# A change to a kernel

A Trainium2 kernel in raw Bass. Each change is traced through the code before it is run; then its result is given, and at the end why.

## The kernel

This version passes the check below. Parts that the changes do not touch are left out, as marked.

~~~python
from contextlib import ExitStack
import math
import numpy as np
import concourse.bass as bass
from concourse import mybir
ALU = mybir.AluOpType
ACT = mybir.ActivationFunctionType
F32 = mybir.dt.float32
F32R = mybir.dt.float32r
I32 = mybir.dt.int32
AX = mybir.AxisListType
P = 128
BATCH, SEQ = 2, 1024
TOKENS = BATCH * SEQ
TILES = TOKENS // P
TB = SEQ // P
BANK = 512
CHUNKS = TOKENS // BANK
CB = SEQ // BANK
HEADS, SUBHEADS, DQ, DV = 8, 16, 8, 16
# ... lines 21 to 25 left out
QUAD = 32
GJ = P // QUAD
GB = SUBHEADS // GJ
GROUPS = BATCH * GB
PROD_ROWS = 3 * DQ
MAX_ROW = PROD_ROWS
ZONES, TOP_K, FF, ROUTER = 8, 3, 512, 32
FC = FF // P
PICKS = TOP_K * BATCH
UZ = CB * FC
# ... lines 36 to 39 left out
ROT_BUFS = 6
WARM_UP = 30
STEPS = SEQ // BANK * TB
ALL_STEPS = GROUPS * STEPS
# ... lines 44 to 57 stand in the diff
C_ID, C_E0, C_E1, C_SEL, C_TRI, C_PLACE, C_ZONE, C_ONE, C_K1, C_END = 0, 128, 192, 256, 512, 576, 600, 624, 752, 753
RING, B_PV = (4, 5, 7), 6
def lead_slots(n):
    return [divmod(x, GJ) for x in range(GJ + n * LEAD_BANKS, GJ + (n + 1) * LEAD_BANKS)]
def lead_ring(t, k):
    if t >= LEAD:
        return RING
    if t == 0:
        return (0, 1)
# ... lines 67 to 83 stand in the diff
        bank = min(ring, key=lambda b: last.get(b, -1))
        before.append(last.get(bank))
        last[bank] = len(banks)
        banks.append(bank)
        if user == (0, GJ - 1):
            last.clear()
    return slots, banks, before
SLOT_OF, SLOT_BANK, SLOT_BEFORE = ring_tables()
assert len(SLOT_BANK) == SLOTS
# ... lines 93 to 99 stand in the diff
O_BANK = (1, 2, 3, B_PV)
PROJ = ((0, 0), (1, 0), (1, 1), (0, 1), (0, 2), (0, 3), (1, 2), (1, 3))
PROJ_BANK = ((4, 5), (6, 0), (1, 4), (5, 6), (4, 5), (4, 5))
STRIP_BANK = (0, 0, 7, 1)
V_BANK = (2, 3, 2, 3)
ADD_AT, LOW_AT = (3, 4), (6, 8)
def proj_bank(k):
    return PROJ_BANK[k // 2][k % 2] if k < EARLY else SLOT_BANK[SLOT_OF["project", k]]
# ... lines 108 to 114 stand in the diff
    with ExitStack() as ctx:
        def sem(name):
            return ctx.enter_context(nc.semaphore(name))
        ps = ctx.enter_context(nc.psum_tensor("ps", [P, 8, BANK], F32))
        base = (nc.sbuf_base + 31) // 32 * 32
        ctx.enter_context(nc.sbuf_tensor("arena", [P, ARENA // 4], F32))
        def region(start, *parts):
            at, made = start, []
            for name, shape, dt in parts:
                made.append(nc.alloc_sbuf_tensor_at(name, shape, dt, offset=base + at))
                at += (4 * math.prod(shape[1:]) + 31) // 32 * 32
            return made, at
        (X, cst, wo_in, identR, XN, V1, xnH, xnL, Q, K, lam_in, w1_in, b1_in, w2_in, b2_in, eps, stats, mv, rstd, shift,
         ss, sd, pooled, hid, rt, wbc, pick, lam_p, lam_e, lt, epsc, limit, lnt, comb, sel, part_max, neg_f, neg_max, max_turned, max_hl), r1 = region(
            0,
            ("X", [P, TILES, P], F32), ("cst", [P, C_END], F32), ("wo_in", [P, P], F32),
            ("identR", [P, P], F32R), ("XN", [P, TILES, P], F32),
            ("V", [P, GROUPS * TB * 2 * QUAD], F32),
            ("xnH", [P, TOKENS], F32R), ("xnL", [P, TOKENS], F32R),
            ("Q", [P, KQ_OWN, SEQ], F32R), ("K", [P, KQ_OWN, SEQ], F32R),
            ("lam_in", [DQ, 4], F32), ("w1_in", [P, ROUTER], F32), ("b1_in", [ROUTER, 1], F32),
            ("w2_in", [ROUTER, ZONES], F32), ("b2_in", [1, ZONES], F32), ("eps", [P, 1], F32),
            ("stats", [P, TILES, 6], F32), ("mv", [P, TILES, 2], F32), ("rstd", [P, TILES], F32), ("shift", [P, TILES], F32),
            ("ss", [P, CHUNKS, QUAD], F32), ("sd", [P, CHUNKS, QUAD], F32), ("pooled", [P, CHUNKS], F32), ("hid", [ROUTER, BATCH], F32), ("rt", [BATCH, 256], F32),
# ... lines 139 to 145 stand in the diff
            ("rope", [P, 2, BANK], F32))
        (ropeH, ropeL, w_in, wH, wL), r3 = region(
            r2, ("ropeH", [P, 2, SEQ], F32R), ("ropeL", [P, 2, SEQ], F32R),
            ("w_in", [P, 5, P], F32), ("wH", [P, 5, P], F32R), ("wL", [P, 5, P], F32R))
        (Vg,), r3b = region(r2, ("Vg", [P, 2, TB, 2, QUAD], F32))
        (wa_raw, wb_raw, waH, waL, wb_f, wbH, wbL, h, hH, hL, rot, vT), r4 = region(
# ... lines 152 to 154 left out
            ("h", [P, HF_BUFS, BANK], F32), ("hH", [P, H_BUFS, BANK], F32R), ("hL", [P, H_BUFS, BANK], F32R),
            ("rot", [P, ROT_BUFS, 2, BANK], F32), ("vT", [P, 2, BANK], F32))
        (E, A, AT, rsum, An, AnT, U), r4b = region(
            r3, ("E", [P, 2, GJ, BANK], F32), ("A", [P, 2, BANK], F32), ("AT", [P, 2, BANK], F32),
# ... lines 159 to 162 left out
        ident = cst[:, C_ID:C_ID + P]
# ... lines 164 to 166 left out
        Qs = [Q[:, i, :] for i in range(KQ_OWN)] + [xnH[:, b * SEQ:(b + 1) * SEQ] for b in range(BATCH)]
        Ks = [K[:, i, :] for i in range(KQ_OWN)] + [xnL[:, b * SEQ:(b + 1) * SEQ] for b in range(BATCH)]
        sq = [V1[:, k * BANK:(k + 1) * BANK] for k in range(2)]
        k_scr = nc.dram_tensor("k_scr", (GROUPS, P, SEQ), F32, kind="Internal").ap()
        q_scr = nc.dram_tensor("q_scr", (GROUPS, P, SEQ), F32, kind="Internal").ap()
        def products(th):
            return AT[:, th, :].rearrange("p (k c) -> p k c", c=QUAD)[:, :, 0:DV]
        x_in = [sem(f"x_in{b}") for b in range(BATCH)]
        c_in, w_arr, s_in, sel_in = sem("c_in"), sem("w_arr"), sem("s_in"), sem("sel_in")
        tab_in = [sem("tab_q"), sem("tab_k")]
        raw_in = [sem(f"raw_in{i}") for i in range(2)]
        scr_out = [sem(f"scr_out{n}") for n in range(2 * BATCH)]
        fill_out, qmax_in, out_done = sem("fill_out"), sem("qmax_in"), sem("out_done")
        kq_in = [sem(f"kq_in{i}") for i in range(KQ_BUFS)]
        sp_waited, pool_waited = sem("sp_waited"), sem("pool_waited")
        fills, fills2 = sem("fills"), sem("fills2")
        zeros_done, warm, mv_done, sd_done, shift_done, xn_done, xa_done = sem("zeros_done"), sem("warm"), sem("mv_done"), sem("sd_done"), sem("shift_done"), sem("xn_done"), sem("xa_done")
        xt_done, xh_done, xl_done, id_done = sem("xt_done"), sem("xh_done"), sem("xl_done"), sem("id_done")
        wh_done, w_split = sem("wh_done"), sem("w_split")
        proj_done, rot_done, rope_done, ropeh_done, ropel_done = (
            sem("proj_done"), sem("rot_done"), sem("rope_done"), sem("ropeh_done"), sem("ropel_done"))
        v_done, v_out = sem("v_done"), sem("v_out")
        vt_ps, vt_done = sem("vt_ps"), sem("vt_done")
        hid_ps, hid_sb, logit_ps, negl, expl, wsel, wb_ps, wbc_done = (
            sem("hid_ps"), sem("hid_sb"), sem("logit_ps"),
            sem("negl"), sem("expl"), sem("wsel"), sem("wb_ps"), sem("wbc_done"))
        pick_done = sem("pick_done")
        strip_ps, strip_out = sem("strip_ps"), sem("strip_out")
        sel_done = sem("sel_done")
        lam_prod, lam_ps, lam_exp, comb_done = sem("lam_prod"), sem("lam_ps"), sem("lam_exp"), sem("comb_done")
        dch = sem("dch")
        wah_done, wa_split, wb_done = sem("wah_done"), sem("wa_split"), sem("wb_done")
# ... lines 199 to 206 stand in the diff
            sem("at_done"), sem("rsum_done"), sem("u_free"))
# ... lines 208 to 213 stand in the diff
            for b in range(BATCH):
                sp.dma_start(X[:, b * TB:(b + 1) * TB, :],
                             x[b * SEQ:(b + 1) * SEQ, :].rearrange("(n p) d -> p n d", p=P)).then_inc(x_in[b], 16)
            for kind in range(2):
                sp.dma_start(tab[:, 2 * kind:2 * kind + 2, :], tables[:, 2 * kind:2 * kind + 2, :]).then_inc(tab_in[kind], 16)
            def fill_rows(scr, source):
                for half in range(2):
                    sp.dma_start(scr[half * GB:(half + 1) * GB].rearrange("g (j s r) t -> (g j) s r t", j=GJ, r=DQ)[:, 3],
# ... lines 222 to 226 left out
            def scratch(n):
# ... lines 228 to 230 left out
                for part, places in ((ropeH, ((0, 1), (0, 2))[kind]), (ropeL, ((2,), (1,))[kind])):
                    for s in places:
                        dst = (q_scr, k_scr)[kind][b * GB + g0:(b + 1) * GB].rearrange(
                            "g (j s r) t -> (g j) s r t", j=GJ, r=DQ)[:, s]
                        sp.dma_start(dst, part[g0 * GJ * DQ:, n % 2, :].bitcast(F32)).then_inc(scr_out[n], 16)
# ... lines 236 to 238 left out
            def raw_load(e, zone):
                sp.sem_inc(sp_waited, 1)
                sp.dma_start(wa_raw[:, e % 2, :], wa[zone]).then_inc(raw_in[e % 2], 16)
                sp.dma_start(wb_raw[:, e % 2, :], wb[zone]).then_inc(raw_in[e % 2], 16)
            def raw_next(e):
                sp.wait_ge(wa_split, e + 1)
                sp.sem_inc(sp_waited, 1)
                sp.wait_ge(wb_done, e + 1)
                raw_load(e + 2, zones[e + 2])
            def kq_load(i):
                sp.sem_inc(sp_waited, 1)
                sp.dma_start(Ks[i % KQ_BUFS].bitcast(F32), k_scr[i]).then_inc(kq_in[i % KQ_BUFS], 16)
# ... lines 251 to 273 stand in the diff
            raw_load(0, zones[0])
            zones += [picked(1)]
            raw_load(1, zones[1])
            scratch(1)
# ... lines 278 to 282 left out
            sp.sem_inc(sp_waited, 1)
            sp.wait_ge(scr_out[0], 48)
            sp.sem_inc(sp_waited, 1)
# ... lines 286 to 298 left out
            sp.sem_inc(sp_waited, 1)
            sp.wait_ge(scr_out[3], 48)
            sp.sem_inc(sp_waited, 1)
            sp.wait_ge(proj_done, PROJECTIONS)
            sp.sem_inc(sp_waited, 1)
            sp.wait_ge(g1_done, UNITS)
            kq_load(KQ_OWN + 1)
            for i, halves in zip(range(KQ_BUFS, GROUPS), ((4, 5), (6, 7), (8,))):
                for hx in halves:
                    max_rows(hx)
                sp.wait_ge(st_done[0], 2 * STEPS * (i - KQ_BUFS + 1))
# ... lines 310 to 317 stand in the diff
                             RES[:, c * FC:(c + 1) * FC, :]).then_inc(out_done, 16)
            sp.wait_ge(out_done, 16 * CHUNKS)
        @block.gpsimd
        def _(pool):
# ... lines 322 to 324 left out
            nc.gpsimd.tensor_tensor(wL[:], w_in[:], wH[:], ALU.subtract).then_inc(w_split, 1)
            def wa_zone(e):
                par = e % 2
                if e:
                    pool.wait_ge(raw_in[par], 32 * (e // 2 + 1))
                    if e >= 2:
                        pool.wait_ge(g1_done, UZ * (e - 1))
                        pool.sem_inc(pool_waited, 1)
                    nc.gpsimd.tensor_copy(waH[:, par, :], wa_raw[:, par, :]).then_inc(wah_done, 1)
                pool.wait_ge(wah_done, e + 1)
                nc.gpsimd.tensor_tensor(waL[:, par, :], wa_raw[:, par, :], waH[:, par, :],
                                        ALU.subtract).then_inc(wa_split, 1)
            def rope_add(m):
                if 2 * m < EARLY:
                    pool.wait_ge(rot_done, 2 * (m + 1))
                else:
                    pool.wait_ge(slot_read, SLOT_OF["project", 2 * m + 1] + 1)
                    pool.sem_inc(pool_waited, 1)
# ... lines 343 to 346 left out
            def rope_low(m):
# ... lines 348 to 350 left out
                if m >= 4 and c == 0:
                    pool.sem_inc(pool_waited, 1)
                    pool.wait_ge(scr_out[kind], 48)
                nc.gpsimd.tensor_tensor(ropeL[:, n % 2, c * BANK:(c + 1) * BANK], rope[:, m % 2, :],
                                        ropeH[:, n % 2, c * BANK:(c + 1) * BANK],
                                        ALU.subtract).then_inc(ropel_done, 1)
            def rope_high(m):
# ... lines 358 to 360 left out
                if c == 0:
                    pool.sem_inc(pool_waited, 1)
                    pool.wait_ge(scr_out[kind], 48)
                nc.gpsimd.tensor_copy(ropeH[:, kind, c * BANK:(c + 1) * BANK], rope[:, m % 2, :]).then_inc(ropeh_done, 1)
            def wb_zone_low(e):
                par = e % 2
                pool.wait_ge(wbh_done, e + 1)
                nc.gpsimd.tensor_tensor(wbL[:, par, :], wb_f[:, par, :], wbH[:, par, :], ALU.subtract).then_inc(wb_split, 1)
            def half_negate(hx):
                pool.wait_ge(neg_f_done, hx + 1)
                if hx >= 2:
                    pool.sem_inc(pool_waited, 1)
                    pool.wait_ge(turned, hx - 1)
                nc.gpsimd.tensor_copy(neg_max[:, hx % 2, 0:16], neg_f[:, hx % 2, :]).then_inc(neg_high, 1)
# ... lines 375 to 380 stand in the diff
                pool.wait_ge(hs_free, n + 1)
                nc.gpsimd.tensor_tensor(hL[:, n % H_BUFS, :], h[:, n % HF_BUFS, :], hH[:, n % H_BUFS, :],
                                        ALU.subtract).then_inc(hl_done, 1)
# ... lines 384 to 410 left out
            def v_group(i, par):
                pool.sem_inc(pool_waited, 1)
                nc.gpsimd.tensor_copy(Vg[:, par].rearrange("p a h d -> p (a h d)"),
                                      V1[:, bass.ts(i, TB * 2 * QUAD)]).then_inc(vg_done, 1)
# ... lines 415 to 417 left out
            pool.sem_inc(u_free, 2)
# ... lines 419 to 422 left out
            def shares_of_rows(a):
                th = a % 2
                pool.wait_ge(rsum_done, a + 1)
                nc.gpsimd.tensor_tensor(
                    U[:, bass.ts(a, HALF_U)].rearrange("p (k c) -> p k c", c=DV), products(th),
                    rsum[:, th, :].unsqueeze(2).broadcast_to([P, NB, DV]), ALU.mult).then_inc(u_free, 1)
                if th and a // 2 + 2 < GROUPS:
                    pool.wait_ge(e_free, 2 + STEPS * (a // 2 + 1))
# ... lines 431 to 438 stand in the diff
        def _(act):
            act.dma_start(cst[:], consts).then_inc(c_in, 16)
            act.dma_start(w_in[:], wqkv).then_inc(w_arr, 16)
            act.dma_start(h[0:QUAD, 0, :], strips).then_inc(sel_in, 16)
            for dst, src in ((w1_in, w1), (b1_in, b1), (w2_in, w2), (b2_in, b2), (lam_in, lam), (wo_in, wo)):
                act.dma_start(dst[:], src).then_inc(s_in, 16)
# ... lines 445 to 447 left out
            nc.scalar.activation(wH[:], w_in[:], ACT.Copy).then_inc(wh_done, 1)
# ... lines 449 to 461 left out
            def rope_high(m):
# ... lines 463 to 467 left out
                nc.scalar.activation(ropeH[:, n % 2, c * BANK:(c + 1) * BANK], rope[:, m % 2, :],
                                     ACT.Copy).then_inc(ropeh_done, 1)
            def strip_evacuate(m):
                kind, c = PROJ[m]
                act.wait_ge(strip_ps, m + 1)
                dst, src = (Qs, Ks)[kind][0][:, c * BANK:(c + 1) * BANK], ps[:, STRIP_BANK[m], :]
                if kind:
                    nc.scalar.activation(dst, src, ACT.Identity, bias=cst[:, C_K1:C_K1 + 1]).then_inc(strip_out, 1)
                else:
                    nc.scalar.activation(dst, src, ACT.Copy).then_inc(strip_out, 1)
            def values_turn(c):
# ... lines 479 to 481 left out
                nc.scalar.activation(vT[:, c % 2, :], ps[:, V_BANK[c], :], ACT.Copy).then_inc(vt_done, 1)
            def values_out(c):
                act.wait_ge(v_done, c + 1)
                for k in range(FC):
                    last = nc.scalar.activation(
# ... lines 487 to 535 left out
            def wb_zone_high(e):
                act.wait_ge(wb_done, e + 1)
                nc.scalar.activation(wbH[:, e % 2, :], wb_f[:, e % 2, :], ACT.Copy).then_inc(wbh_done, 1)
            def sums_copy(c):
                act.wait_ge(hs_free, H_BUFS + sum_steps(c))
                nc.scalar.activation(zT[:, c * BANK:(c + 1) * BANK], ps[:, c, :], ACT.Copy).then_inc(z_out, 1)
# ... lines 542 to 557 left out
            def exps(n, par, pairs=(0, 1)):
                for jj in pairs:
                    act.wait_ge(st_done[jj], 2 * n + 2)
                    act.wait_ge(e_free, n + 1)
                    nc.scalar.activation(
                        E[:, par, 2 * jj:2 * jj + 2, :].rearrange("p j t -> p (j t)"),
# ... lines 564 to 569 left out
            def roots(c, end):
                act.wait_ge(ss_done, end)
                nc.scalar.activation(sd[:, c:end, :], ss[:, c:end, :], ACT.Sqrt, scale=1.0 / DV,
                                     bias=epsc[:, 0:1]).then_inc(std_done, 1)
            def evacuate(a, th):
# ... lines 575 to 580 stand in the diff
            for s in range(ALL_STEPS):
                if s + 1 < ALL_STEPS:
# ... lines 583 to 589 stand in the diff
            roots(CHUNKS - 1, CHUNKS)
            for k, c in enumerate(TAIL_ORDER):
                act.wait_ge(o_ps, k + 1)
                nc.scalar.activation(RES[:, c * FC:(c + 1) * FC, :].rearrange("p n d -> p (n d)"), ps[:, O_BANK[c], :],
                                     ACT.Copy).then_inc(o_done, 1)
        @block.vector
        def _(dve):
# ... lines 597 to 602 left out
            def statistics(b):
                dve.wait_ge(x_in[b], 16)
                for n in range(b * TB, (b + 1) * TB):
                    last = nc.vector.bn_stats(stats[:, n, :], X[:, n, :])
# ... lines 607 to 610 left out
            def normal(b):
# ... lines 612 to 618 left out
                nc.vector.scalar_tensor_tensor(shift[:, b * TB:(b + 1) * TB], mv[:, b * TB:(b + 1) * TB, 0], -1.0, r,
                                               ALU.mult, ALU.mult).then_inc(shift_done, 1)
                for n in range(b * TB, b * TB + FC):
                    nc.vector.tensor_scalar(XN[:, n, :], X[:, n, :], mv[:, n, 0:1], rstd[:, n:n + 1],
                                            ALU.subtract, ALU.mult).then_inc(xn_done, 1)
            def xn_low(c):
                dve.wait_ge(xh_done, c + 1)
                nc.vector.tensor_tensor(xnL[:, c * BANK:(c + 1) * BANK], ps[:, c, :],
                                        xnH[:, c * BANK:(c + 1) * BANK], ALU.subtract).then_inc(xl_done, 1)
            def rotary(m, parts=(0, 1)):
                kind, c = PROJ[m]
                c = c % CB
                for r in parts:
# ... lines 632 to 637 left out
                    nc.vector.tensor_tensor(rot[:, m % ROT_BUFS, r, :], ps[:, proj_bank(k), :],
                                            tab[:, 2 * kind + r, c * BANK:(c + 1) * BANK],
                                            ALU.mult).then_inc(rot_done if k < EARLY else slot_read, 1)
            def reduce_slot(t, k):
                tile, sh, j = t // 2, t % 2, PLACE[k]
                dve.wait_ge(slot_made[j], t + 1)
                x = SLOT_OF[t, k]
                nc.vector.tensor_reduce(part_max[:, tile // FC % 2, j * FC + tile % FC, sh:sh + 1],
# ... lines 646 to 664 stand in the diff
                    dve.wait_ge(qmax_in, half_in(hx - 2))
                nc.vector.transpose(max_turned[:, hx % 2, :].bitcast(F32),
                                    neg_max[:, hx % 2, :].bitcast(F32)).then_inc(turned, 1)
            statistics(0)
# ... lines 669 to 676 left out
            nc.vector.tensor_tensor(lam_p[:], lam_in[:, 0:4:2], lam_in[:, 1:4:2], ALU.mult).then_inc(lam_prod, 1)
# ... lines 678 to 681 left out
            def wb_zone(e):
                par = e % 2
                dve.wait_ge(raw_in[par], 32 * (e // 2 + 1))
# ... lines 685 to 687 left out
                nc.vector.tensor_scalar(wb_f[:, par, :], wb_raw[:, par, :], w, None, ALU.mult).then_inc(wb_done, 1)
            dve.wait_ge(logit_ps, 1)
            nc.vector.tensor_reduce(rt[:, 0:1], ps[0:BATCH, 7, 16:16 + ZONES], AX.X, ALU.max,
                                    negate=True).then_inc(negl, 1)
# ... lines 692 to 721 left out
            nc.vector.tensor_scalar(rt[:, 48:48 + TOP_K], rt[:, 32:32 + TOP_K], rt[:, 4:5], None,
                                    ALU.mult).then_inc(wsel, 1)
# ... lines 724 to 735 left out
            def lambdas():
# ... lines 737 to 750 left out
                nc.vector.scalar_tensor_tensor(comb[:], cst[:, C_E1:C_E1 + 2 * QUAD], nlc, comb[:],
                                               ALU.mult, ALU.add).then_inc(comb_done, 1)
# ... lines 753 to 759 left out
            def query_rows(a, th, part):
                if part == 0:
                    dve.wait_ge(a_out, a + 1)
                if part < 2:
                    h = slice(part * BANK // 2, (part + 1) * BANK // 2)
                    nc.vector.transpose(AT[:, th, h], A[:, th, h]).then_inc(at_done, 1)
                else:
# ... lines 767 to 777 stand in the diff
                                        ALU.add).then_inc(ss_done, 1)
            def shares(c, end):
                last_one = int(end == CHUNKS)
                dve.wait_ge(std_done, last_one + 1)
                nc.vector.reciprocal(sd[:, c:end, :], sd[:, c:end, :]).then_inc(rcp_done, 1)
                dve.wait_ge(rcp_done, last_one + 1)
                nc.vector.scalar_tensor_tensor(sd[:, c:end, :], ss[:, c:end, :], limit[:, 0:1], sd[:, c:end, :],
                                               ALU.is_le, ALU.mult).then_inc(rms_done, 1)
                dve.wait_ge(rms_done, last_one + 1)
            def normalise(c, count):
                nc.vector.scalar_tensor_tensor(
                    An[:, c * FC:(c + 1) * FC, :].rearrange("p n (h v) -> p (n h) v", v=DV),
                    ps[:, HEADS_BANK[c], :].rearrange("p (n v) -> p n v", v=DV), 1.0 - LAMBDA_INIT,
                    sd[:, c, :].unsqueeze(2).broadcast_to([P, QUAD, DV]), ALU.mult, ALU.mult).then_inc(an_done, 1)
                dve.wait_ge(an_done, count)
                nc.vector.transpose(AnT[:, c * BANK:(c + 1) * BANK],
                                    An[:, c * FC:(c + 1) * FC, :].rearrange("p n d -> p (n d)")).then_inc(ant_done, 1)
            rotary(EARLY // 2 + 1, (0,))
            for s in range(ALL_STEPS):
                for t, k in max_slots(s):
                    reduce_slot(t, k)
                if s == 0:
                    rotary(EARLY // 2 + 1, (1,))
                if s >= TB and s % TB < 3:
# ... lines 802 to 814 stand in the diff
            square_sums(3)
            shares(CHUNKS - 1, CHUNKS)
            normalise(3, 3)
            normalise(2, 4)
        @block.tensor
        def _(pe):
            mm = nc.tensor.matmul
            def keep_warm(n):
                for _ in range(n):
                    mm(ps[:, 7, :], Q[:, 1, 0:P], Q[:, 1, 0:BANK], start=True, stop=True)
# ... lines 825 to 827 left out
            def turn(c):
                pe.wait_ge(xa_done if c % CB else xn_done, FC * (c // CB + 1))
                for k in range(FC):
                    last = nc.tensor.transpose(ps[:, c, k * P:(k + 1) * P], XN[:, c * FC + k, :], ident)
                last.then_inc(xt_done, 1)
# ... lines 833 to 863 left out
            def values(c):
# ... lines 865 to 867 left out
                t = slice(c * BANK, (c + 1) * BANK)
                three(ps[:, V_BANK[c], :], wH[:, 4, :], wL[:, 4, :], xnH[:, t], xnL[:, t], True, True).then_inc(vt_ps, 1)
            def values_turn(c):
                pe.wait_ge(vt_done, c + 1)
                for k in range(FC):
                    last = nc.tensor.transpose(ps[:, V_BANK[c], k * P:(k + 1) * P], vT[:, c % 2, k * P:(k + 1) * P], ident)
                last.then_inc(v_done, 1)
            def ring_free(x):
                if SLOT_BEFORE[x] is not None:
# ... lines 877 to 887 stand in the diff
                if g == 0:
                    if k == 0 and t in (0, 1, TB):
                        pe.wait_ge(strip_out, (2, 3, 4)[(0, 1, TB).index(t)])
                elif tile % TB == 0 and sh == 0 and k == 0:
                    pe.wait_ge(kq_in[g % KQ_BUFS], 32 * (g // KQ_BUFS + (1 if g % KQ_BUFS else 0)))
# ... lines 893 to 898 stand in the diff
            pe.wait_ge(w_split, 1)
            for k in range(4):
                project(k)
# ... lines 902 to 905 left out
            mm(ps[:, 7, 32:34], cst[0:DQ, C_ONE:C_ONE + P], lam_p[:], start=True, stop=True).then_inc(lam_ps, 1)
# ... lines 907 to 909 left out
            mm(ps[0:ROUTER, 7, 8:8 + BATCH], w1_in[:], pooled[:, 0:CHUNKS:CB], start=True, stop=False)
            mm(ps[0:ROUTER, 7, 8:8 + BATCH], w1_in[:], pooled[:, 1:CHUNKS:CB], start=False, stop=True).then_inc(hid_ps, 1)
# ... lines 912 to 926 left out
            for b in range(BATCH):
                last = mm(ps[:, 7, 64 + b * TOP_K:64 + (b + 1) * TOP_K], cst[0:BATCH, C_SEL + b * P:C_SEL + (b + 1) * P],
                          rt[:, 48:48 + TOP_K], start=True, stop=True)
            last.then_inc(wb_ps, 1)
# ... lines 931 to 951 left out
            def first(n):
                c, f, par = chunk(n), n % FC, n // UZ % 2
# ... lines 954 to 957 left out
            def second(n):
                f = n % FC
                end = n // UZ % TOP_K == TOP_K - 1 and f == FC - 1
                par, f = n // UZ % 2, slice(f * P, (f + 1) * P)
                mm(ps[:, chunk(n), :], wbH[:, par, f], hH[:, n % H_BUFS, :], start=False, stop=False, skip_group_check=True)
                mm(ps[:, chunk(n), :], wbL[:, par, f], hH[:, n % H_BUFS, :], start=False, stop=False, skip_group_check=True)
                mm(ps[:, chunk(n), :], wbH[:, par, f], hL[:, n % H_BUFS, :], start=False, stop=end,
                   skip_group_check=True).then_inc(hs_free, 1)
            pe.wait_ge(rot_done, 8)
            pe.wait_ge(wa_split, 1)
            pe.sem_inc(hs_free, H_BUFS)
# ... lines 969 to 971 left out
            pe.wait_ge(slot_read, GJ)
# ... lines 973 to 976 left out
            def heads_sum(c):
                b, th = c // CB, c % CB
                if c == 0:
                    pe.wait_ge(comb_done, 1)
# ... lines 981 to 987 stand in the diff
            def score(n, k):
                g, th, st, j = n // STEPS, n // TB % 2, n % TB, PLACE[k]
# ... lines 990 to 995 stand in the diff
                    j = PLACE[k]
                    last = mm(ps[QUAD * j:QUAD * (j + 1), B_PV, :], Vg[:, par, st, j // 2, :], E[:, s % 2, k, :],
                              start=(st == 0), stop=(st == TB - 1), skip_group_check=True)
                last.then_inc(e_free, 1)
            for n in range(UNITS):
# ... lines 1001 to 1003 left out
                for c in range(CB, CHUNKS):
                    if n == UZ * TOP_K + (c - CB) * FC:
                        pe.wait_ge(slot_read, last_lead_slot((c,)) + 1)
# ... lines 1007 to 1022 left out
                if n == UNITS - 1:
                    pe.wait_ge(qmax_in, half_in(0))
                    pe.wait_ge(slot_read, last_lead_slot((0, 1)) + 1)
                    pe.sem_inc(e_free, 2)
                    score(0, 0)
                    score(0, 1)
# ... lines 1029 to 1034 left out
            score(0, 2)
            score(0, 3)
            for s in range(ALL_STEPS):
                nxt = s + 1
                made = max_slots(s)
# ... lines 1040 to 1062 stand in the diff
                    pe.wait_ge(vg_done, s // STEPS + 1)
                if s == 0:
# ... lines 1065 to 1072 stand in the diff
                for k in range(FC):
                    mm(ps[:, O_BANK[c], k * P:(k + 1) * P], zT[:, (c * FC + k) * P:(c * FC + k + 1) * P], ident,
                       start=False, stop=False, skip_group_check=True)
            def product(c, count):
                pe.wait_ge(ant_done, count)
                for k in range(FC):
                    last = mm(ps[:, O_BANK[c], k * P:(k + 1) * P], AnT[:, (c * FC + k) * P:(c * FC + k + 1) * P],
                              wo_in[:], start=False, stop=k == FC - 1, skip_group_check=True)
                last.then_inc(o_ps, 1)
            pe.wait_ge(exp_done, 2 * ALL_STEPS)
            residual(0)
# ... lines 1084 to 1090 stand in the diff
def feature_order():
    e = np.arange(P).reshape(2, 2, 2, DV)
    return e.transpose(1, 2, 0, 3).reshape(P)
def shape_constants():
# ... lines 1095 to 1097 left out
    for j in range(GJ):
        for i in range(QUAD):
            c[QUAD * j + i, (C_E0 if j % 2 == 0 else C_E1) + (j // 2) * QUAD + i] = 1
# ... lines 1101 to 1153 left out
~~~

## The check

Each version is built for the chip and then run in the instruction-level simulator with its race detector on. The run must end, and the outputs must be finite and agree with the reference within bounds. A version can fail by a data race, a semaphore race, a deadlock, NaN or inf, wrong values, a read of memory that it has not written, or a refusal by the build. The simulator fills memory that was never written with NaN and refuses most reads of bytes that still belong to an earlier tile. The race detector takes semaphore waits and drains, with what follows from them, as order. Queue order serves between TensorE's matmuls and transposes, except in the row-tile case below; on another engine it does not order a compute instruction's write after an earlier compute instruction's read, whatever the distance. It also counts as data races, when nothing orders them, two engines on one PSUM bank and 32-partition quadrant, reads included; two matmuls from different row tiles of one tiling mode into one bank and quadrant; and two Pool instructions in which different Q7 cores both read or both write the same 16 partitions, the cores being counted from each operand's start partition. A wait on an engine's compute instruction covers its earlier compute instructions. Most reads of SBUF or PSUM bytes last written under another tensor's name are refused, padding included.

## Change 1, to the kernel above

~~~diff
--- before.py
+++ after.py
@@ -44,14 +44,16 @@
 UG = TB * GJ
 ALL_UNITS = GROUPS * UG
 QUADS = 2 * GROUPS * TB
+QB = BANK // 2
 KQ_OWN, KQ_BUFS = 3, 5
 LEAD_BANKS = 3
 LEAD = UNITS * LEAD_BANKS // GJ + 1
 EARLY, PROJECTIONS = 12, 16
 LATE = PROJECTIONS - EARLY
-SLOTS = 2 * ALL_UNITS + LATE + 1
-TURN_AT = 2
-MAX_STEPS = 116
+SLOTS = 2 * ALL_UNITS + LATE + 4
+QUARTERS_FROM, QUARTER_STEPS = ALL_STEPS - 2 * TB, TB // 2
+TURN_BEHIND = [TB * (h + 1) + 2 if TB * (h + 1) + 2 < LEAD else TB * (h + 1) for h in range(2 * GROUPS - 2)]
+MAX_STEPS, PACE_STEPS = 121, 98
 NB = BANK // QUAD
 HALF_U = NB * DV
 ARENA = 206 * 1024
@@ -67,17 +69,24 @@
     n = (GJ * (t - 1) + k) // LEAD_BANKS
     return (4, 5, 2, 3) if n < 22 else (4, 5, 3, 0) if n < 26 else (4, 5, 0, 1) if n < UNITS - 2 else (4, 5, 6, 7)
 def max_slots(s):
+    own = GJ * 2 * TB
     def up_to(n):
-        return 4 * LEAD + min(4 * (QUADS - LEAD), -(-n * 4 * (QUADS - LEAD) // MAX_STEPS))
+        if n <= PACE_STEPS:
+            return GJ * LEAD - (-n * (GJ * (QUADS - LEAD) - own) // PACE_STEPS)
+        return GJ * QUADS - own + min(own, -(-(n - PACE_STEPS) * own // (MAX_STEPS - PACE_STEPS)))
     return [divmod(x, 4) for x in range(up_to(s), up_to(s + 1))]
 LATE_BEHIND = [lead_slots(UNITS - 2)[-1]] + [(LEAD - 1, GJ - 1)] * 2 + [max_slots(0)[-1]]
+QUARTER_ENDS = [(QUADS - 2 * TB + 4 * q + 3, GJ - 1) for q in range(4)]
+QUARTER_BEHIND = [(t + 1, k) for t, k in QUARTER_ENDS[:3]]
 def ring_tables():
     users = []
     for t in range(QUADS):
         for k in range(GJ):
             users.append(((t, k), lead_ring(t, k)))
+            if (t, k) in QUARTER_BEHIND:
+                users.append((("quarter", QUARTER_BEHIND.index((t, k))), RING))
             users += [(("project", EARLY + i), RING) for i in range(LATE) if LATE_BEHIND[i] == (t, k)]
-    users.append((("half", 2 * GROUPS - 1), RING))
+    users.append((("quarter", 3), RING))
     slots, banks, before, last = {}, [], [], {}
     for user, ring in users:
         slots[user] = len(banks)
@@ -93,7 +102,7 @@
 def last_lead_slot(banks, steps=UNITS):
     t, k = lead_slots(steps - 1)[-1]
     return max(x for x in range(SLOT_OF[t, k] + 1) if SLOT_BANK[x] in banks)
-HEADS_AT = (MAX_STEPS + 4, MAX_STEPS + 5, ALL_STEPS - 3)
+HEADS_AT = (MAX_STEPS + 2, MAX_STEPS + 3, MAX_STEPS + 4)
 PLACE = (0, 2, 1, 3)
 TAIL_ORDER = (0, 1, 3, 2)
 HEADS_BANK = RING + (0,)
@@ -108,7 +117,7 @@
 def sum_steps(c):
     return UZ * TOP_K * (c // CB + 1) - FC * (CB - 1 - c % CB)
 def half_in(hx):
-    return 16 * 2 * (P // QUAD) * (hx + 1) if hx < 2 * GROUPS - 1 else half_in(hx - 1) + 16 * 2
+    return 16 * 2 * (P // QUAD) * (hx + 1) if hx < 2 * GROUPS - 2 else half_in(hx - 1) + 16 * 2
 def strip(j):
     return slice(QUAD * j, QUAD * (j + 1))
 def build(nc, x, wqkv, wo, lam, w1, b1, w2, b2, wa, wb, consts, strips, tables, out):
@@ -139,7 +148,7 @@
             ("wbc", [P, PICKS], F32), ("pick", [BATCH, TOP_K], I32), ("lam_p", [DQ, 2], F32), ("lam_e", [P, 2], F32),
             ("lt", [P, 8], F32), ("epsc", [P, 1], F32), ("limit", [P, 1], F32), ("lnt", [P, 2, TB], F32), ("comb", [P, 2 * QUAD], F32),
             ("sel", [QUAD, 4, P], F32R), ("part_max", [P, 2, 16, 2], F32), ("neg_f", [P, 2, 16], F32),
-            ("neg_max", [P, 2, QUAD], F32R), ("max_turned", [P, 2, QUAD], F32R), ("max_hl", [2 * 16, P], F32R))
+            ("neg_max", [P, 2, QUAD], F32R), ("max_turned", [P, 2, QUAD], F32R), ("max_hl", [16, 4, P], F32R))
         (tab, rope), r2 = region(
             r1,
             ("tab", [P, 4, SEQ], F32),
@@ -199,8 +208,8 @@
         wbh_done, wb_split, h_done, hl_done = sem("wbh_done"), sem("wb_split"), sem("h_done"), sem("hl_done")
         g1_done, gelu_done, hs_free, z_out = sem("g1_done"), sem("gelu_done"), sem("hs_free"), sem("z_out")
         slot_made = [sem(f"made{j}") for j in range(GJ)]
-        turned, half_made, slot_read, neg_f_done, neg_high, neg_done = (
-            sem("turned"), sem("half_made"), sem("slot_read"), sem("neg_f_done"), sem("neg_high"), sem("neg_done"))
+        turned, quarter_made, slot_read, neg_f_done, neg_high, neg_done = (
+            sem("turned"), sem("quarter_made"), sem("slot_read"), sem("neg_f_done"), sem("neg_high"), sem("neg_done"))
         st_done = [sem("st_first"), sem("st_second")]
         exp_done, e_free, vg_done, a_out, at_done, rsum_done, u_free = (
             sem("exp_done"), sem("e_free"), sem("vg_done"), sem("a_out"),
@@ -208,6 +217,7 @@
         heads_ps, sq_done, ss_done, std_done, rcp_done, rms_done, an_done, ant_done, o_ps, o_done = (
             sem("heads_ps"), sem("sq_done"), sem("ss_done"), sem("std_done"), sem("rcp_done"), sem("rms_done"),
             sem("an_done"), sem("ant_done"), sem("o_ps"), sem("o_done"))
+        u_last = sem("u_last")
         block = ctx.enter_context(nc.Block())
         @block.sync
         def _(sp):
@@ -251,23 +261,23 @@
                 sp.dma_start(Qs[i % KQ_BUFS].bitcast(F32), q_scr[i]).then_inc(kq_in[i % KQ_BUFS], 16)
             def max_rows(hx):
                 i, half = hx // 2, hx % 2
-                last = hx == 2 * GROUPS - 1
-                if last:
-                    sp.wait_ge(slot_read, SLOT_OF["half", hx] + 1)
-                else:
-                    sp.wait_ge(turned, hx + 1)
+                sp.wait_ge(turned, hx + 1)
                 for part in range(2):
                     dst = Qs[i % KQ_BUFS][MAX_ROW + part:P:QUAD, half * BANK:(half + 1) * BANK].bitcast(F32)
                     dst = dst.rearrange("j (t c) -> j t c", c=P)
-                    if last:
-                        sp.dma_start(dst,
-                                     max_hl[16 * part:16 * (part + 1), :].bitcast(F32)).then_inc(qmax_in, 16)
-                        continue
                     for a in range(P // QUAD):
                         rows = slice(QUAD * a + 16 * part, QUAD * a + 16 * (part + 1))
                         sp.dma_start(dst[:, :, QUAD * a:QUAD * (a + 1)],
                                      max_turned[rows, half, :].bitcast(F32)).then_inc(qmax_in, 16)
                 sp.wait_ge(qmax_in, half_in(hx))
+                sp.sem_inc(sp_waited, 1)
+            def quarter_rows(q):
+                sp.wait_ge(slot_read, SLOT_OF["quarter", q] + 1)
+                for part in range(2):
+                    dst = Qs[(GROUPS - 1) % KQ_BUFS][MAX_ROW + part:P:QUAD, q * QB:(q + 1) * QB].bitcast(F32)
+                    sp.dma_start(dst.rearrange("j (t c) -> j t c", c=P),
+                                 max_hl[8 * part:8 * (part + 1), q, :].bitcast(F32)).then_inc(qmax_in, 16)
+                sp.wait_ge(qmax_in, half_in(2 * GROUPS - 2 + q))
                 sp.sem_inc(sp_waited, 1)
             sp.wait_ge(pick_done, 2)
             zones = [picked(0)]
@@ -310,8 +320,10 @@
                 sp.sem_inc(sp_waited, 1)
                 sp.wait_ge(st_done[1], 2 * STEPS * (i - KQ_BUFS + 1))
                 kq_load(i)
-            for hx in range(9, 2 * GROUPS):
+            for hx in range(9, 2 * GROUPS - 2):
                 max_rows(hx)
+            for q in range(4):
+                quarter_rows(q)
             for k, c in enumerate(TAIL_ORDER):
                 sp.wait_ge(o_done, k + 1)
                 sp.dma_start(out[c * BANK:(c + 1) * BANK, :].rearrange("(n p) d -> p n d", p=P),
@@ -375,6 +387,17 @@
                 pool.wait_ge(neg_high, hx + 1)
                 nc.gpsimd.tensor_tensor(neg_max[:, hx % 2, 16:32], neg_f[:, hx % 2, :], neg_max[:, hx % 2, 0:16],
                                         ALU.subtract).then_inc(neg_done, 1)
+            def quarter_negate(q):
+                hx, par = 2 * GROUPS - 2 + q // 2, q // 2
+                f, high = slice(8 * (q % 2), 8 * (q % 2) + 8), slice(16 * (q % 2), 16 * (q % 2) + 8)
+                low = slice(16 * (q % 2) + 8, 16 * (q % 2) + 16)
+                pool.wait_ge(neg_f_done, 2 * GROUPS - 1 + q)
+                pool.sem_inc(pool_waited, 1)
+                pool.wait_ge(turned, min(hx - 1, 2 * GROUPS - 2))
+                nc.gpsimd.tensor_copy(neg_max[:, par, high], neg_f[:, par, f]).then_inc(neg_high, 1)
+                pool.wait_ge(neg_high, 2 * GROUPS - 1 + q)
+                nc.gpsimd.tensor_tensor(neg_max[:, par, low], neg_f[:, par, f], neg_max[:, par, high],
+                                        ALU.subtract).then_inc(neg_done, 1)
             def h_low(n):
                 pool.wait_ge(gelu_done, n + 1)
                 pool.sem_inc(pool_waited, 1)
@@ -431,8 +454,10 @@
                     v_group(a // 2 + 2, a // 2 % 2)
             for s in range(ALL_STEPS):
                 for t, k in max_slots(s - 1) if s else ():
-                    if t % TB == TB - 1 and k == GJ - 1:
+                    if t % TB == TB - 1 and k == GJ - 1 and t < QUADS - 2 * TB:
                         half_negate(t // TB)
+                    if (t, k) in QUARTER_ENDS:
+                        quarter_negate(QUARTER_ENDS.index((t, k)))
                 if s % TB == 3 and s > TB:
                     shares_of_rows(s // TB - 1)
         @block.scalar
@@ -575,6 +600,11 @@
                 act.wait_ge(e_free, 2 + TB * (a + 1))
                 act.wait_ge(u_free, a + 1)
                 nc.scalar.activation(A[:, th, :], ps[:, B_PV, :], ACT.Copy).then_inc(a_out, 1)
+            def evacuate_quarter(q):
+                act.wait_ge(e_free, 2 + ALL_STEPS - TB + QUARTER_STEPS * (q + 1))
+                act.wait_ge(u_free, 2 * GROUPS)
+                cols = slice(q * QB, (q + 1) * QB)
+                nc.scalar.activation(A[:, 1, cols], ps[:, B_PV, cols], ACT.Copy).then_inc(a_out, 1)
             exps(0, 0, (0,))
             sums_copy(CHUNKS - 1)
             exps(0, 0, (1,))
@@ -583,7 +613,10 @@
                     exps(s + 1, (s + 1) % 2)
                 if s in HEADS_AT:
                     squares(HEADS_AT.index(s))
-                if (s + 1) % TB == 0:
+                if s >= ALL_STEPS - TB:
+                    if (s + 1) % QUARTER_STEPS == 0:
+                        evacuate_quarter((s - (ALL_STEPS - TB)) // QUARTER_STEPS)
+                elif (s + 1) % TB == 0:
                     evacuate(s // TB, s // TB % 2)
             roots(0, CHUNKS - 1)
             squares(CHUNKS - 1)
@@ -646,19 +679,30 @@
                                         ps[:, SLOT_BANK[x], :], AX.X, ALU.max).then_inc(slot_read, 1)
                 if k < GJ - 1:
                     return
-                if t % TB == TB - 1:
+                if (t, k) in QUARTER_ENDS:
+                    q = QUARTER_ENDS.index((t, k))
+                    dve.wait_ge(slot_read, x + 1)
+                    hx, par, two = 2 * GROUPS - 2 + q // 2, q // 2, slice(2 * (q % 2), 2 * (q % 2) + 2)
+                    dve.wait_ge(neg_done, hx - 1)
+                    nc.vector.tensor_reduce(neg_f[:, par, 8 * (q % 2):8 * (q % 2) + 8].rearrange("p (j t) -> p j t", j=GJ),
+                                            part_max[:, par, :, :].rearrange("p (j t) s -> p j t s", j=GJ)[:, :, two],
+                                            AX.X, ALU.max, negate=True).then_inc(neg_f_done, 1)
+                elif t % TB == TB - 1:
                     hx = t // TB
                     dve.wait_ge(slot_read, x + 1)
                     if hx >= 2:
                         dve.wait_ge(neg_done, hx - 1)
                     nc.vector.tensor_reduce(neg_f[:, hx % 2, :], part_max[:, hx % 2, :, :], AX.X, ALU.max,
                                             negate=True).then_inc(neg_f_done, 1)
-                if t % TB == TURN_AT and t > TB:
-                    turn_half(t // TB - 1)
+                if t in TURN_BEHIND:
+                    turn_half(TURN_BEHIND.index(t))
+                if (t, k) in QUARTER_BEHIND:
+                    quarter_out(QUARTER_BEHIND.index((t, k)))
                 if t == QUADS - 1:
-                    dve.wait_ge(half_made, 1)
-                    nc.vector.tensor_copy(max_hl[:], ps[0:2 * 16, SLOT_BANK[SLOT_OF["half", 2 * GROUPS - 1]],
-                                                        0:P]).then_inc(slot_read, 1)
+                    quarter_out(3)
+            def quarter_out(q):
+                dve.wait_ge(quarter_made, q + 1)
+                nc.vector.tensor_copy(max_hl[:, q, :], ps[0:16, SLOT_BANK[SLOT_OF["quarter", q]], 0:P]).then_inc(slot_read, 1)
             def turn_half(hx):
                 dve.wait_ge(neg_done, hx + 1)
                 if hx >= 2:
@@ -767,11 +811,19 @@
                     dve.wait_ge(at_done, 2 * a + 2)
                     nc.vector.reciprocal(rsum[:, th, :],
                                          AT[:, th, :].rearrange("p (k c) -> p k c", c=QUAD)[:, :, DV]).then_inc(rsum_done, 1)
-            def normalise_last():
-                a = 2 * GROUPS - 1
-                dve.wait_ge(rsum_done, a + 1)
-                nc.vector.tensor_tensor(U[:, a * HALF_U:].rearrange("p (k c) -> p k c", c=DV), products(1),
-                                        rsum[:, 1, :].unsqueeze(2).broadcast_to([P, NB, DV]), ALU.mult).then_inc(u_free, 1)
+            def quarter_rows(q):
+                a, n = 2 * GROUPS - 1, NB // 2
+                blocks = slice(q * n, (q + 1) * n)
+                dve.wait_ge(a_out, a + 1 + q)
+                nc.vector.transpose(AT[:, 1, q * QB:(q + 1) * QB], A[:, 1, q * QB:(q + 1) * QB]).then_inc(at_done, 1)
+                dve.wait_ge(at_done, 2 * a + 1 + q)
+                nc.vector.reciprocal(rsum[:, 1, blocks], AT[:, 1, :].rearrange("p (k c) -> p k c", c=QUAD)[:, blocks, DV]
+                                     ).then_inc(rsum_done, 1)
+                dve.wait_ge(rsum_done, a + 1 + q)
+                nc.vector.tensor_tensor(
+                    U[:, a * HALF_U + q * HALF_U // 2:a * HALF_U + (q + 1) * HALF_U // 2].rearrange("p (k c) -> p k c", c=DV),
+                    products(1)[:, blocks], rsum[:, 1, blocks].unsqueeze(2).broadcast_to([P, n, DV]),
+                    ALU.mult).then_inc(u_last, 1)
             def square_sums(c):
                 dve.wait_ge(sq_done, c + 1)
                 nc.vector.tensor_reduce(ss[:, c, :], sq[c % 2].rearrange("p (n v) -> p n v", v=DV), AX.X,
@@ -802,13 +854,13 @@
                     query_rows(s // TB - 1, (s // TB - 1) % 2, s % TB)
                 if s == MAX_STEPS:
                     lambdas()
-                if s == HEADS_AT[1] + 2:
+                if s == HEADS_AT[1] + 1:
                     square_sums(0)
                     square_sums(1)
-            square_sums(2)
-            for part in range(3):
-                query_rows(2 * GROUPS - 1, 1, part)
-            normalise_last()
+                if s == HEADS_AT[2] + 1:
+                    quarter_rows(0)
+                    square_sums(2)
+            quarter_rows(1)
             shares(0, CHUNKS - 1)
             normalise(0, 1)
             normalise(1, 2)
@@ -877,11 +929,12 @@
                     pe.wait_ge(slot_read, SLOT_BEFORE[x] + 1)
                 elif SLOT_BANK[x] < CB and x >= GJ:
                     pe.wait_ge(z_out, SLOT_BANK[x] + 1)
-            def half_transpose(hx):
-                x = SLOT_OF["half", hx]
-                pe.wait_ge(neg_done, hx + 1)
+            def quarter_transpose(q):
+                x = SLOT_OF["quarter", q]
+                pe.wait_ge(neg_done, 2 * GROUPS - 1 + q)
                 ring_free(x)
-                nc.tensor.transpose(ps[0:32, SLOT_BANK[x], 0:P], neg_max[:, hx % 2, :].bitcast(F32), ident).then_inc(half_made, 1)
+                nc.tensor.transpose(ps[0:16, SLOT_BANK[x], 0:P],
+                                    neg_max[:, q // 2, 16 * (q % 2):16 * (q % 2) + 16].bitcast(F32), ident).then_inc(quarter_made, 1)
             def max_slot(t, k):
                 tile, sh, j = t // 2, t % 2, PLACE[k]
                 g, x = tile // TB, SLOT_OF[t, k]
@@ -893,6 +946,8 @@
                 ring_free(x)
                 mm(ps[:, SLOT_BANK[x], :], Qs[g % KQ_BUFS][strip(j), tile % TB * P:(tile % TB + 1) * P],
                    Ks[g % KQ_BUFS][strip(j), sh * BANK:(sh + 1) * BANK], start=True, stop=True).then_inc(slot_made[j], 1)
+                if (t, k) in QUARTER_BEHIND:
+                    quarter_transpose(QUARTER_BEHIND.index((t, k)))
             turn(0)
             turn(1)
             keep_warm(2)
@@ -981,7 +1036,10 @@
                     pe.wait_ge(slot_read, SLOTS)
                 for g in range(GB):
                     a, rows = 2 * (b * GB + g) + th, 2 * QUAD * (g % 2)
-                    pe.wait_ge(u_free, 2 + a + 1)
+                    if a < 2 * GROUPS - 1:
+                        pe.wait_ge(u_free, 2 + a + 1)
+                    else:
+                        pe.wait_ge(u_last, 2)
                     o = ps[rows:rows + 2 * QUAD, HEADS_BANK[c], :].rearrange("p (k r c) -> p k r c", r=2, c=DV)
                     last = mm(o[:, :, g // 2, :], comb[:], U[:, a * HALF_U:(a + 1) * HALF_U], start=True, stop=True)
                 last.then_inc(heads_ps, 1)
@@ -990,6 +1048,31 @@
                 rows, buf = strip(j), g % KQ_BUFS
                 mm(ps[:, k, :], Ks[buf][rows, st * P:(st + 1) * P], Qs[buf][rows, th * BANK:(th + 1) * BANK],
                    start=True, stop=True).then_inc(st_done[k // 2], 1)
+            def quarter_tile(n, u):
+                return (n - QUARTERS_FROM) // QUARTER_STEPS, (n - QUARTERS_FROM) % QUARTER_STEPS * 2 + u
+            def scores(n, pair):
+                if n < QUARTERS_FROM:
+                    score(n, 2 * pair)
+                    score(n, 2 * pair + 1)
+                    return
+                buf = (GROUPS - 1) % KQ_BUFS
+                for u in range(2):
+                    q, st = quarter_tile(n, u)
+                    for k in (2 * pair, 2 * pair + 1):
+                        rows = strip(PLACE[k])
+                        last = mm(ps[:, k, u * QB:(u + 1) * QB], Ks[buf][rows, st * P:(st + 1) * P],
+                                  Qs[buf][rows, q * QB:(q + 1) * QB], start=True, stop=True, skip_group_check=True)
+                        if u:
+                            last.then_inc(st_done[pair], 1)
+            def quarter_v(n, par):
+                for u in range(2):
+                    q, st = quarter_tile(n, u)
+                    for k in range(GJ):
+                        j = PLACE[k]
+                        last = mm(ps[QUAD * j:QUAD * (j + 1), B_PV, q % 2 * QB:(q % 2 + 1) * QB], Vg[:, par, st, j // 2, :],
+                                  E[:, n % 2, k, u * QB:(u + 1) * QB], start=(st == 0), stop=(st == TB - 1),
+                                  skip_group_check=True)
+                last.then_inc(e_free, 1)
             def probs_v(s, par):
                 st = s % TB
                 for k in range(GJ):
@@ -1040,23 +1123,23 @@
                 for t, k in made[:1]:
                     max_slot(t, k)
                 if nxt < ALL_STEPS:
-                    if nxt % TB == 0:
+                    if nxt < QUARTERS_FROM and nxt % TB == 0:
                         pe.wait_ge(qmax_in, half_in(nxt // TB))
+                    if nxt >= QUARTERS_FROM and nxt % QUARTER_STEPS == 0:
+                        pe.wait_ge(qmax_in, half_in(2 * GROUPS - 2 + (nxt - QUARTERS_FROM) // QUARTER_STEPS))
                     pe.wait_ge(exp_done, 2 * s + 1)
-                    score(nxt, 0)
-                    score(nxt, 1)
+                    scores(nxt, 0)
                 for t, k in made[1:2]:
                     max_slot(t, k)
                 if nxt < ALL_STEPS:
                     pe.wait_ge(exp_done, 2 * s + 2)
-                    score(nxt, 2)
-                    score(nxt, 3)
+                    scores(nxt, 1)
                 for t, k in made[2:]:
                     max_slot(t, k)
                 if s == 0:
                     project(EARLY + 3)
                 if s == MAX_STEPS:
-                    half_transpose(2 * GROUPS - 1)
+                    quarter_transpose(3)
                 if s in HEADS_AT:
                     heads_sum(HEADS_AT.index(s))
                 if s % STEPS == 0:
@@ -1065,8 +1148,13 @@
                     pe.wait_ge(slot_read, last_lead_slot((B_PV,)) + 1)
                 elif s % TB == 0:
                     pe.wait_ge(a_out, s // TB)
+                elif s == ALL_STEPS - QUARTER_STEPS:
+                    pe.wait_ge(a_out, 2 * GROUPS)
                 pe.wait_ge(exp_done, 2 * s + 2)
-                probs_v(s % STEPS, s // STEPS % 2)
+                if s < QUARTERS_FROM:
+                    probs_v(s % STEPS, s // STEPS % 2)
+                else:
+                    quarter_v(s, s // STEPS % 2)
             def residual(c):
                 mm(ps[:, O_BANK[c], :], ident, X[:, c * FC:(c + 1) * FC, :].rearrange("p n d -> p (n d)"),
                    start=True, stop=False, skip_group_check=True)
@@ -1084,7 +1172,7 @@
             heads_sum(3)
             residual(1)
             residual(2)
-            pe.wait_ge(a_out, 2 * GROUPS)
+            pe.wait_ge(a_out, 2 * GROUPS + 1)
             residual(3)
             for k, c in enumerate(TAIL_ORDER):
                 product(c, k + 1)
~~~

### Trace

1. Diff in order, without judgement.
 - Constants: QB, SLOTS, QUARTERS_FROM, QUARTER_STEPS, TURN_BEHIND, MAX_STEPS 121, PACE_STEPS 98.
 - `max_slots` pacing; QUARTER_ENDS and QUARTER_BEHIND; four "quarter" users in `ring_tables`; HEADS_AT; `half_in`.
 - `max_hl` becomes [16, 4, P]; `quarter_made` replaces `half_made`; new `u_last`.
 - SP: `quarter_rows` and `qmax_in`. Pool: `quarter_negate`. ACT: `evacuate_quarter`, bank 6, `a_out`.
 - DVE: quarter reduce, `quarter_out`, `quarter_rows`, moved `square_sums`.
 - PE: `quarter_transpose`, `scores`, `quarter_v`, new `a_out` and `u_last` waits.

2. Numbers. GROUPS 8, TB 8, GJ 4, ALL_STEPS 128 and QUADS 128 follow. The constants computing UNITS are hidden, but the name and its uses give UZ*PICKS = 48, so LEAD = 37. QUARTERS_FROM = 112 and QUARTER_STEPS = 4. TURN_BEHIND = 10, 18, 26, 34, 40, 48, ..., 112. Slot users: 512 + 4 late + 4 quarters = 520 = SLOTS, so the assertion holds.

3. Pacing. `up_to(0)` = 148, `up_to(1)` = 152, `up_to(98)` = 448, `up_to(121)` = 512. Every slot is made once, and `max_slots(0)[-1]` is (37, 3). QUARTER_ENDS are t = 115, 119, 123, 127; the outputs stand behind 116, 120, 124 and after the end.

4. Space. `max_hl` grows from 512 to 2048 bytes. The printed sizes give r1 = 86368, r2 = 106848, r3 = 130912. If the seven weight buffers are 4096 bytes each, then with rot 24576 and vT 4096 the sum is 188256, leaving 22688 of 210944. Before, 24224 was left. The h buffers come in 2048-byte units: eleven take 22528 and fit both times; twelve, 24576, fitted neither time. With eleven, the close margin of 160 bytes still fits; the hidden shapes limit this sum.

5. Does the quarter data keep its layout? Rows t = 112 to 115 are tiles 0 and 1 of group 7. The reduce reads `[:, :, two]`, shape [P,4,2,2], into eight columns ordered (j t). Pool writes high to 0:8 and low to 8:16, or 16:24 and 24:32. The transpose puts part p at rows 8p to 8p+7. The DMA writes `(j, t, c)` = 4, 2, 128 from those 8 rows. The orders match, and each `max_hl[:, q, :]` is written by `quarter_out` before its DMA, which waits `SLOT_OF["quarter", q] + 1`.

6. Are the reused buffers ordered? Quarters 0 and 1 write `neg_f[:, 0]` after `neg_done` 13; quarters 2 and 3 write `neg_f[:, 1]` after 14. Those cover halves 12 and 13. Pool writes `neg_max` after `turned` 13 or 14, that is after `turn_half(12)` or `turn_half(13)`. `part_max[:, 0]` is rewritten from t = 112; `turn_half(12)`, at t = 104, waited `neg_done` 13, which follows the reduce of half 12. For parity 1, rewritten from t = 120, `turn_half(13)` at t = 112 does the same.

7. Counts. `neg_f_done`, `neg_high` and `neg_done` are 14 from halves, then 15+q. `half_in(13)` = 1792, then 1824, 1856, 1888, 1920; each quarter adds two DMAs of 16. PE waits index 14 + (nxt-112)//4 at nxt = 112, 116, 120, 124.

8. Can the max-row DMA race a max matmul, which reads all 32 rows of a strip? Quarter q alters only columns q*256 to q*256+255. Both key halves of those tiles are finished at t = 112+4q+3, k = 3, and reduced before the negate. Later slots read later columns. No overlap.

9. Can PE or DVE wait for ever? Slot (115,3) is 463, made at s = 103; Pool negates at its step 104; (116,3) is 467 at s = 104, where PE transposes. Pool needs only DVE's step 103 there. Quarter 1: slots 479 and 483, steps 109 and 110. Quarter 2: 495 and 499, steps 114 and 116. Quarter 3: 511 at s = 120; DVE then waits `quarter_made` 4, given by PE at s = 121. PE up to that point needs exps of 121 and `a_out` 15; `evacuate(14)` needs `u_free` 15, reached by `shares_of_rows(12)` (the initial 2 plus 13), so DVE's step 120 is not in the cycle. The rows for nxt = 124 are awaited at s = 123, after s = 121.

10. Earlier turns: half 13 is turned behind slot 451, s = 99, and PE wants it at s = 103. `turn_half(4)` at slot 163, s = 4, needs Pool's step 4, which needs the reduce of slot 159 at s = 3. SP's order also holds: `turn_half(8)` near s = 47 wants `half_in(6)`, behind scores of step 15.

11. Scores. For n = 112, u = 0, 1 gives q 0, key tiles 0 and 1; n = 115 gives 6 and 7; n = 127 gives q 3, tiles 6 and 7. Bank k always takes row tile PLACE[k], so no two row tiles share a bank. The Trainium skill's PSUM page says that `first_mm` clears bits, not data, so the second half's start leaves the first half's scores. `st_done` still gains two per pair and step, with both increments on u = 1.

12. Bank 6. Quarter 1's start at n = 116 clears bits of columns 0:256, whose group has already ended at n = 115; their data stay. At n = 120, `a_out` 15 orders the new writes after `evacuate(14)`. At n = 124 PE waits `a_out` 16, so ACT's read of columns 0:256 and PE's writes do not meet. `evacuate_quarter(0)` waits `e_free` 126, all steps through 123; quarter 1 waits 130. The final `a_out` is 15 + 2 = 17, what `residual(3)` waits for.

13. Last rows. `u_free` 16 covers Pool's use of AT[1] and rsum[1] for a = 13, and reaches DVE through `a_out`. `at_done` is 30, then 31 and 32; `rsum_done` is 15, then 16 and 17. Each quarter has 8 blocks and writes 128 elements of U. `heads_sum(3)` waits `u_last` 2, both halves.

14. Heads. HEADS_AT = 123, 124, 125. `heads_sum(0)` waits SLOTS and `comb_done`; DVE issues `lambdas` at 121. `heads_sum(2)` needs `u_free` 17, from Pool's step 123, fed by DVE's step 122. DVE sums 0 and 1 at 125 and 2 at 126 after `a_out` 16, issued by ACT at 123. `squares` is not printed; a wait there for an earlier `ss_done` is met at DVE's step 125, without a cycle.

15. Forecast. No fault was found. The riskiest new access is the second quarter's write into bank 6 beside the evacuation of the first, closed by `pe.wait_ge(a_out, 2 * GROUPS)`. The remaining risk lies in hidden arena shapes and `squares`. The version should pass.

Verdict before the run: it passes the check (chance of passing: 86 in 100).

### Result

The version passed the check. It also gave the right result on a Trainium2 chip.

## Why change 1 passed

A near version failed with a semaphore race:

~~~text
SemaphoreRace: DVE (I-3539) increments semaphore 194:u_free from 17 to 18 and is not ordered after PE (I-6794)'s wait for it >= 17, which can be met by Pool (I-928) (incremented it to 17) and also by this update: on hardware the wait may pass after either.
~~~

From that version to this one:

~~~diff
--- before.py
+++ after.py
@@ -218,4 +218,5 @@
             sem("heads_ps"), sem("sq_done"), sem("ss_done"), sem("std_done"), sem("rcp_done"), sem("rms_done"),
             sem("an_done"), sem("ant_done"), sem("o_ps"), sem("o_done"))
+        u_last = sem("u_last")
         block = ctx.enter_context(nc.Block())
         @block.sync
@@ -823,5 +824,5 @@
                     U[:, a * HALF_U + q * HALF_U // 2:a * HALF_U + (q + 1) * HALF_U // 2].rearrange("p (k c) -> p k c", c=DV),
                     products(1)[:, blocks], rsum[:, 1, blocks].unsqueeze(2).broadcast_to([P, n, DV]),
-                    ALU.mult).then_inc(u_free, 1)
+                    ALU.mult).then_inc(u_last, 1)
             def square_sums(c):
                 dve.wait_ge(sq_done, c + 1)
@@ -1036,5 +1037,8 @@
                 for g in range(GB):
                     a, rows = 2 * (b * GB + g) + th, 2 * QUAD * (g % 2)
-                    pe.wait_ge(u_free, 2 + a + 1)
+                    if a < 2 * GROUPS - 1:
+                        pe.wait_ge(u_free, 2 + a + 1)
+                    else:
+                        pe.wait_ge(u_last, 2)
                     o = ps[rows:rows + 2 * QUAD, HEADS_BANK[c], :].rearrange("p (k r c) -> p k r c", r=2, c=DV)
                     last = mm(o[:, :, g // 2, :], comb[:], U[:, a * HALF_U:(a + 1) * HALF_U], start=True, stop=True)
~~~

The weakest place is the count that lets PE read `U`. In `heads_sum(2)` the last wait is for a = 14: `pe.wait_ge(u_free, 2 + a + 1)`, value 17. Here only Pool raises `u_free`: `pool.sem_inc(u_free, 2)`, then one per `shares_of_rows`, so 17 means that the a = 14 rows are written.

The near version let DVE's `quarter_rows` add to the same semaphore. That DVE work waits for `a_out` 16, and `evacuate_quarter(0)` behind it asks only for `u_free` 16, which is Pool's a = 13. Nothing orders it after Pool's a = 14 or PE's wait. The message names this pair: Pool's update to 17 and DVE's from 17 to 18, either of which can meet the wait for 17. If DVE's came first, PE could read unwritten a = 14 rows; that order was not run on a chip.

By the code, the near version's wait for a = 15 was for 18, although two DVE halves brought the total to 19, so the second half was not covered. The message does not name this.

With `ALU.mult).then_inc(u_last, 1)` and `pe.wait_ge(u_last, 2)`, each semaphore has one incrementing engine and 2 means both halves. The deciding rule, that a wait must not be satisfiable by an unordered different update, comes from the message.

The trace in hindsight. The forecast was right. Step 13 came closest to the deciding point: "`heads_sum(3)` waits `u_last` 2, both halves". Step 14 correctly traces `u_free` 17 to Pool's step 123. Neither asks whether another engine can raise `u_free`, the risk that the near version exposes, so the reasons close it only partly. Step 4 rested on the unprinted weight and h buffer shapes, step 14 on the unprinted `squares`; the pass settles that the build finds space and that no cycle arises. The choice of `quarter_made` order, bank 6 reuse and `max_hl` layout also held in the run, as steps 5, 9 and 12 argued.

To carry over. When a change moves the last production of a buffer to another engine or splits it in two, list every engine that increments the semaphore and check that each wait value can be reached only by the updates it is meant to cover, with all pieces counted.
